# A change to a kernel

A Trainium2 kernel in raw Bass. Each change is traced through the code before it is run; then its result is given, and at the end why.

## The inputs

From the reference program:

~~~python
kernel_name = 'mk_xattn_ffn_d4_seqx_r8_a664a6'
~~~

The reference program's inputs, by name, type and shape:

~~~text
x: float32 [8, 128, 128]
ctx_1024: float32 [8, 128, 128]
mask_Bx1xSxS2_bk0: bool [8, 1, 128, 128]
L0_xattn_Wq: float32 [128, 128]
L0_xattn_Wk: float32 [128, 128]
L0_xattn_Wv: float32 [128, 128]
L0_xattn_Wo: float32 [128, 128]
L0_ffn_Ws: float32 [128, 8]
L0_ffn_bs: float32 [8]
L0_ffn_W1: float32 [8, 128, 512]
L0_ffn_b1: float32 [8, 512]
L0_ffn_W2: float32 [8, 512, 128]
L0_ffn_b2: float32 [8, 128]
L1_xattn_W_q: float32 [128, 128]
L1_xattn_W_k: float32 [128, 128]
L1_xattn_W_v: float32 [128, 128]
L1_xattn_W_proj: float32 [128, 128]
L1_xattn_b_proj: float32 [128]
L1_ffn_w_gate: float32 [384, 128]
L1_ffn_w_up: float32 [384, 128]
L1_ffn_w_down: float32 [128, 384]
L2_xattn_Wq: float32 [128, 128]
L2_xattn_bq: float32 [128]
L2_xattn_Wkv: float32 [128, 256]
L2_xattn_bkv: float32 [256]
L2_xattn_Wo: float32 [128, 128]
L2_xattn_bo: float32 [128]
L2_ffn_centroids: float32 [8, 128]
L2_ffn_ln_g: float32 [8, 128]
L2_ffn_ln_b: float32 [8, 128]
L2_ffn_W1: float32 [8, 128, 512]
L2_ffn_b1: float32 [8, 512]
L2_ffn_W2: float32 [8, 512, 128]
L2_ffn_b2: float32 [8, 128]
L3_xattn_Wq: float32 [16, 128, 8]
L3_xattn_bq: float32 [16, 8]
L3_xattn_Wk: float32 [16, 128, 8]
L3_xattn_bk: float32 [16, 8]
L3_xattn_Wv: float32 [16, 128, 8]
L3_xattn_bv: float32 [16, 8]
L3_xattn_Wo: float32 [128, 128]
L3_xattn_bo: float32 [128]
L3_ffn_routers: float32 [4, 128, 16]
L3_ffn_W1: float32 [16, 128, 512]
L3_ffn_W2: float32 [16, 512, 128]
~~~

## The kernel

This version passes the check below. Parts that the changes do not touch are left out, as marked.

~~~python
import concourse.bass as bass
from concourse import mybir
from contextlib import ExitStack
F32 = mybir.dt.float32
BF16 = mybir.dt.bfloat16
I32 = mybir.dt.int32
U32 = mybir.dt.uint32
U8 = mybir.dt.uint8
ALU = mybir.AluOpType
ACT = mybir.ActivationFunctionType
AX = mybir.AxisListType
P = 128
B = 8
D = 128
# ... lines 15 to 18 left out
KB = 4
PHASES = 2 * 8 + 3
F = 512
# ... lines 22 to 24 left out
E8, E16 = 8, 16
SB = 32
NS = P // SB
XG = 8
# ... lines 29 to 31 left out
NG = GS + GD
# ... lines 33 to 36 left out
RW = 2 * P + 4
PAD_ID = B * P
OLD = [B, NG, NG, NG]
FIRST = NG - 3
NT = 4
BITS = [26, 22, 18, 14, 10, 6, 2, 0]
# ... lines 43 to 65 left out
        self.layer, self.kind, self.E, self.nb = layer, kind, E, nb
        self.before, self.par = before, par
# ... lines 68 to 76 left out
def build(nc, a, out):
    ctx = ExitStack()
    with ctx:
# ... lines 80 to 82 left out
        def S(name):
            if name not in sems:
                sems[name] = ctx.enter_context(nc.semaphore(name))
            return sems[name]
# ... lines 87 to 89 left out
        xn = sb("xn", [P, B, D])
# ... lines 91 to 149 left out
        b2p = sb("b2p", [E8, D])
# ... lines 151 to 161 left out
        erev = sb("erev", [P, E16])
        c1 = sb("c1", [P, E16])
        blocks = sb("blocks", [P, E16 + 1])
        before = sb("before", [P, E16 + 1])
# ... lines 166 to 187 left out
        tok = sb("tok", [P, NG], I32)
# ... lines 189 to 193 left out
        hs = sb("hs", [P, F])
        hT = sb("hT", [P, F])
# ... lines 196 to 210 left out
        ohT = scr[0:E8, 1024:1024 + B * P]
# ... lines 212 to 228 left out
        rows = scr[:, 0:NG * RW].rearrange("p (g c) -> p g c", g=NG)
# ... lines 230 to 237 left out
        padded = sb("padded", [P, NG])
# ... lines 239 to 249 left out
        erevn = wqTf[:, NG * E16:2 * NG * E16].rearrange("p (b e) -> p b e", b=NG)
# ... lines 251 to 259 left out
        psum = ctx.enter_context(nc.psum_tensor("psum", [P, 8, 512], F32))
        bank = [psum[:, n, :] for n in range(8)]
# ... lines 262 to 280 left out
        def pool_attention(pool, L, tiles):
            n0 = B * L
            for i in tiles:
                if i == KB and L in OB:
                    pool.wait_ge(S("ld_bo"), 16 * 5)
                    pool.tensor_tensor(x[:, :, :], x[:, :, :], bo[:, OB[L], :].unsqueeze(1).to_broadcast([P, B, D]), ALU.add
                                       ).then_inc(S("x_biased"), 1)
                for c in range(2):
                    pool.wait_ge(S("k_copied"), 4 * L + 2 * (i // 4) + c + 1)
                    if i >= KB:
                        pool.wait_ge(S(f"weights_ps{c}"), n0 + i - KB + 1)
                    pool.tensor_tensor(Km[:, i % KB, c, :, :], KT[:, c, i, :].unsqueeze(1).to_broadcast([P, 2, P]),
                                       hmask2[:, :].unsqueeze(2).to_broadcast([P, 2, P]), ALU.mult
                                       ).then_inc(S(f"km_ready{c}"), 1)
# ... lines 295 to 298 left out
        def act_attention(act, L):
            n0 = B * L
            def copies(dst, src_sem, done, row, which):
                for n in which:
                    h, c = n // 2, n % 2
                    act.wait_ge(S(src_sem), 4 * L + n + 1)
                    act.activation(dst[:, c, 4 * h:4 * h + 4, :].rearrange("p b k -> p (b k)"), bank[4 + n],
                                   ACT.Identity, bias=bcol[:, row, c:c + 1]).then_inc(S(done), 1)
# ... lines 307 to 336 left out
        def tile_stats(dve, tiles, src):
            for b in tiles:
                last = dve.bn_stats(stats[:, b, :], src[:, b, :])
            return last
        def part_variance(dve, link, n, i, last):
            link(dve, last)
            for b in PARTS[n][i]:
                last = dve.bn_aggr(mv[:, b, :], stats[:, b, :])
            last.then_inc(S("var_ready"), 1)
# ... lines 346 to 356 left out
        def dve_values(dve, L):
            if L > 0:
                dve.wait_ge(S("ld_bo"), 16 * 5)
            for n in range(2):
# ... lines 361 to 363 left out
                if L in VB:
                    for b in range(4):
                        last = dve.tensor_tensor(dst[:, b], src[:, b],
                                                 bv[:, VB[L], :].rearrange("p (h d) -> p h d", h=H), ALU.add)
                else:
                    last = dve.tensor_copy(dst, src)
            last.then_inc(S("v_copied"), 1)
        def dve_attention(dve, link, L):
# ... lines 372 to 419 left out
            for i in range(B + 2):
# ... lines 421 to 431 left out
                if i >= B:
                    dve.wait_ge(S("x_res"), n0 + i - 2)
                    last = tile_stats(dve, [i - 3], x)
# ... lines 435 to 447 left out
                if 2 < i < B:
                    dve.wait_ge(S("x_res"), n0 + i - 2)
                    last = tile_stats(dve, [i - 3], x)
# ... lines 451 to 460 left out
            normalise_tiles(dve, n, 1, x, xn, PARTS[n][1])
        def unread(pe, b, n):
            for _ in range(n):
                pe.matmul(bank[b], identb[:, :], spareb, start=True, stop=True)
# ... lines 465 to 467 left out
        def pe_xnT(pe, m, ready, n):
            for b in range(B):
                if b == ENDED[0].stop:
                    unread(pe, 5, 5)
                pe.wait_ge(S(ready), n + b + 1)
                ins = pe.transpose(bank[b // 4][:, P * (b % 4):P * (b % 4) + P], xn[:, b, :], ident[:, :])
                if b % 4 == 3:
                    ins.then_inc(S("xnT_ps"), 1)
        def pe_attention(pe, L):
# ... lines 477 to 484 left out
            if L == 3:
                pe.wait_ge(S("y_ready"), M0.nb + M1.nb)
                pe.wait_ge(S("hT_copied"), M0.nb + M1.nb)
# ... lines 488 to 491 left out
            def phase(p, n):
# ... lines 493 to 508 left out
                if scoring:
                    for s in (n, n + 2):
                        rows = slice(32 * s, 32 * s + 32)
                        ins = pe.matmul(bank[2 * c + s // 2][:, 2 * P * n:2 * P * n + 2 * P], QT[rows, c, i, :],
                                        Km[rows, i % KB, c, :, :].rearrange("p v k -> p (v k)"),
# ... lines 514 to 516 left out
                if weighing:
                    for v in range(2):
                        for s in (1 - n, 3 - n):
                            rows = slice(32 * s, 32 * s + 32)
                            k = P * (2 * (1 - n) + v)
                            ins = pe.matmul(bank[WU + s // 2][:, k:k + P], Km[rows, j % KB, d, v, :], Qa[rows, d, :],
# ... lines 523 to 568 left out
            def turn_outputs(i):
# ... lines 570 to 572 left out
                elif i + 2 == B:
# ... lines 574 to 584 left out
            def turn(n):
                for b in HALVES[n]:
                    pe.wait_ge(S("xn_ready"), XR[L] + b + 1)
                    ins = pe.transpose(bank[6 * n][:, P * (b % 4):P * (b % 4) + P], xn[:, b, :], ident[:, :])
# ... lines 589 to 597 left out
                                wv[:, L, :], start=True, stop=True)
                if b % 4 == 3:
                    ins.then_inc(S("v_ps"), 1)
            if L == 1:
# ... lines 602 to 607 stand in the diff
            pe.wait_ge(S("k_copied"), 4 * L + 3)
            turn(1)
            pe.wait_ge(S("q_copied"), 4 * L + 1)
            phase(0, 0)
# ... lines 612 to 624 left out
            turn_maxima(0)
            phase(2, 1)
            for i in range(B):
                ahead = i + 1 < B
# ... lines 629 to 634 stand in the diff
                if i > 0:
                    attend(i - 1, 1)
                if i > 1:
                    out_project(i - 2)
                if i == 0 and L > 0:
                    unread(pe, 6, 4)
# ... lines 641 to 645 left out
                phase(2 * i + 4, 1)
                attend(i, 0)
                if ahead and L == 0:
                    turn_maxima(i + 1)
# ... lines 650 to 655 stand in the diff
            out_transpose(B - 2)
            if L == 0:
                pe.wait_ge(S("fill_ready"), 2)
            unread(pe, 0, 2)
            turn_outputs(B - 1)
            out_project(B - 2)
            unread(pe, 0, 4)
            out_transpose(B - 1)
            unread(pe, 0, 2)
            out_project(B - 1)
            unread(pe, 0, 3)
        def steps(nb, first, last, step):
            for j in range(first, last):
                step(j, j % 2, lambda d, j=j: 0 <= j + d < nb)
        def expert(eng, m, j):
            return j
        def pe_blocks(pe, m, pick):
            n0 = m.before
            w1, w2 = W1[m.layer], W2[m.layer]
            def tokens(j, p):
# ... lines 676 to 678 left out
                pe.transpose(bank[0][:, 0:P], xs[:, p, :], ident[:, :]).then_inc(S("xsT_ps"), 1)
            def hidden(j, p):
                e = expert(pe, m, j)
                pe.wait_ge(S("xsT_copied"), n0 + j + 1)
                pe.matmul(bank[1], xsT[:, p, :], w1[:, bass.ds(e * F, F)], start=True, stop=True
                          ).then_inc(S("h_ps"), 1)
            def transposes(j):
# ... lines 686 to 688 left out
                for c in range(FC):
                    ins = pe.transpose(bank[2][:, P * c:P * c + P], hs[:, P * c:P * c + P], ident[:, :])
                ins.then_inc(S("hT_ps"), 1)
            def combine(j, p):
                pe.wait_ge(S("y_ready"), n0 + j + 1)
# ... lines 694 to 697 left out
            def outputs(j, p):
                e = expert(pe, m, j)
                pe.wait_ge(S("hT_copied"), n0 + j + 1)
                if due(n0 + j):
                    pe.wait_ge(S("y_ready"), n0 + j)
                for c in range(FC):
                    ins = pe.matmul(bank[3][:, 0:D], hT[:, P * c:P * c + P], w2[:, bass.ds(e * F + P * c, D)],
# ... lines 705 to 719 left out
            steps(m.nb, -1, m.nb + 2, step)
        def act_blocks(act, m):
            n0 = m.before
            def hidden(j, p):
# ... lines 724 to 726 left out
                act.activation(hs[:, :], hb[:, :], ACT.Gelu_apprx_tanh).then_inc(S("h_ready"), 1)
# ... lines 728 to 730 left out
            steps(m.nb, -1, m.nb + 1, step)
        def dve_blocks(dve, link, m, hots, chosen):
            n0 = m.before
            def copy_hT(j):
# ... lines 735 to 737 left out
                dve.tensor_copy(hT[:, :], bank[2]).then_inc(S("hT_copied"), 1)
            def copy_xsT(j, p):
                dve.wait_ge(S("xsT_ps"), n0 + j + 1)
# ... lines 741 to 743 left out
            def hidden(j):
                e = expert(dve, m, j)
                dve.wait_ge(S("h_ps"), n0 + j + 1)
                bias = b1r[:, bass.ds(e, 1), :].rearrange("p a f -> p (a f)")
                if due(n0 + j):
                    dve.wait_ge(S("h_ready"), n0 + j)
                dve.tensor_tensor(hb[:, :], bank[1], bias, ALU.add).then_inc(S("hb_ready"), 1)
            def outputs(j, p):
                e = expert(dve, m, j)
                bias = b2r[:, e, :]
# ... lines 754 to 757 left out
                dve.tensor_scalar(oh[:, p, :], tokf, idxf[:, bass.ds(j, 1)], rv[:, bass.ds(j, 1)],
                                  ALU.is_equal, ALU.mult)
                dve.tensor_tensor(ys[:, p, :], bank[3][:, 0:D], bias, ALU.add).then_inc(S("y_ready"), 1)
# ... lines 761 to 773 left out
            steps(m.nb, -1, m.nb + 1, step)
# ... lines 775 to 797 left out
        def dve_softmax(dve, link, k, E, bias=None):
            v = lambda t: t[:, 0:B * E].rearrange("p (b e) -> p b e", b=B)
            dve.wait_ge(S("logits"), k.logits + 1)
            if bias is None:
                link(dve, dve.tensor_copy(lg[:, 0:B * E], bank[4][:, 0:B * E]))
            else:
                link(dve, dve.tensor_tensor(v(lg), v(bank[4]), bias.unsqueeze(1).to_broadcast([P, B, E]), ALU.add))
# ... lines 805 to 815 left out
        def pe_choice(pe):
            pe_xnT(pe, 1, "xn_ready", B)
            unread(pe, 5, 3)
# ... lines 819 to 829 left out
            ins.then_inc(S("late_ps"), 1)
            pe.wait_ge(S("tokens_numbered"), 2)
            pe.wait_ge(S("late_copied"), 5)
            for r in range(len(BITS)):
# ... lines 834 to 839 stand in the diff
            pe.wait_ge(S("late_copied"), 6)
            pe.wait_ge(S("pick_step"), 2)
            pe_prefix(pe, E16).then_inc(S("pick_ps"), 1)
            pe.wait_ge(S("tokens_numbered"), 3)
# ... lines 844 to 851 left out
            for e in range(3):
                pick(e)
                if e > 0:
                    unread(pe, 3, 4 * e)
            pe.wait_ge(S("sums_clear"), 1)
            pe_blocks(pe, M0, pick)
        def dve_choice(dve, link):
            dve_softmax(dve, link, M0, E8, bs8[:, :]).then_inc(S("probs"), 1)
            for r, bit in enumerate(BITS):
                dve.tensor_scalar(kv[:, r:r + 1], iotp[:, :], ROWS - 1 if r + 1 < len(BITS) else 3, bit,
                                  ALU.bitwise_and, ALU.logical_shift_left)
            link(dve, dve.memset(lowf[:, 0:1], 0.0))
            for r in range(WHOLE):
                last = dve.tensor_scalar(kvm[:, r:r + 1], kv[:, r + 1:r + 2], -2.0 ** BITS[r], None, ALU.add)
            link(dve, last)
            rows = psum[:, 6:8, :].rearrange("p a n -> p (a n)")
            digit = lambda r: bank[4 + r % 2][:, 400 + r:401 + r]
            dve.wait_ge(S("probsT"), 1)
            def test(r, limit):
                link(dve, dve.tensor_scalar(above, rows, limit.bitcast(F32), None, ALU.is_ge, ALU.add,
                                            accum_out=cnt[:, :]))
                dve.tensor_scalar(enough[:, :], cnt[:, :], CAP - 0.5, 0.25 if r + 1 == len(BITS) else 2.0 ** BITS[r],
                                  ALU.is_ge, ALU.mult).then_inc(S("enough"), 1)
            limit = kv[:, 0:1]
            for r in range(WHOLE):
                test(r, limit)
                if r > 0:
                    link(dve, dve.scalar_tensor_tensor(lowf[:, 0:1], digit(r - 1), -2.0 ** BITS[r - 1], lowf[:, 0:1], ALU.add, ALU.add))
# ... lines 880 to 885 left out
            link(dve, dve.scalar_tensor_tensor(lowf[:, 0:1], digit(r - 1), -2.0 ** BITS[r - 1], lowf[:, 0:1], ALU.add, ALU.add))
            link(dve, dve.tensor_scalar(lowf[:, 1:2], lowf[:, 0:1], -2.0 ** BITS[r], None, ALU.add))
# ... lines 888 to 890 left out
            for r in range(WHOLE + 1, len(BITS)):
                test(r, cand)
                if r + 1 < len(BITS):
                    link(dve, dve.tensor_tensor(base, low, kv[:, r + 1:r + 2], ALU.bitwise_or))
                dve.wait_ge(S("digit_ps"), r + 1)
                link(dve, dve.tensor_scalar(delta, digit(r), -2.0 ** BITS[r], None, ALU.add))
                if r + 1 < len(BITS):
# ... lines 898 to 902 left out
            over = ohb[:, 0:B * E16].rearrange("p (b g e) -> p b g e", b=B, g=2)
# ... lines 904 to 933 left out
            dve.wait_ge(S("combined"), M0.nb)
            def add(n):
                xv = x[:, 4 * n:4 * n + 4, :].rearrange("p b d -> p (b d)")
                dve.tensor_tensor(xv, xv, bank[6 + n], ALU.add).then_inc(S("x_combined"), 1)
                dve.wait_ge(S("x_combined"), n + 1)
            sum_and_normalise(dve, link, XL[1], add)
        def pool_choice(pool, link):
            def gather(j):
                p = j % 2
                if due(j - 1):
                    pool.wait_ge(S("xsT_ps"), j - 1)
                pool.indirect_dma_start(xs[:, p, :], None, xn_d[:, :], bass.IndirectOffsetOnAxis(idx[:, j:j + 1], 0)
# ... lines 946 to 966 left out
        def dve_quantised_weights(dve, link):
            v = wqr[:, :, :].rearrange("p n (k i) -> p (n k) i", i=32)
            wide = lambda t: t[:, :].unsqueeze(2).to_broadcast([P, 36, 32])
            flat = wqr[:, :, :].rearrange("p n k -> p (n k)")
# ... lines 971 to 975 left out
            link(dve, dve.tensor_scalar(flat, flat, WMAX, -WMAX - 1.0, ALU.min, ALU.max))
            link(dve, dve.tensor_scalar(flat, flat, MAGIC, MAGIC, ALU.add, ALU.subtract))
# ... lines 978 to 993 left out
        def act_later_weights(act):
            act.wait_ge(S("late_ps"), 1)
            for n, dst in enumerate((wq[:, 1, :, 0:DH], wk[:, 1, :, 0:DH])):
# ... lines 997 to 1006 left out
        def act_keep(act):
            act.wait_ge(S("late_ps"), 6)
            act.activation(keepT[:, :, :], psum[:, 2:4, :].rearrange("p a (b q) -> p (a b) q", b=4), ACT.Copy, scale=-1.0 / FILL, bias=1.0).then_inc(S("late_copied"), 1)
        def scale_of(k):
            return qs[:, k, :] if k < 3 else qo[:, k - 3, :]
        def dve_scale(dve, link, k, unit=None):
# ... lines 1013 to 1030 left out
        def dve_quantised(dve, link):
# ... lines 1032 to 1043 left out
            def row_max_products(which):
                for n in range(6):
                    dve.wait_ge(S("gu_ps"), 6 * which + n + 1)
                    c, k, h = GU[n] if which == 0 else GU[n // 2 + 3 * (n % 2)]
                    last = dve.tensor_reduce(rs[:, n:n + 1], bank[k], AX.X, ALU.max, apply_absolute_value=True)
# ... lines 1049 to 1058 left out
            for c in range(QC):
# ... lines 1060 to 1062 left out
                last = dve.tensor_reduce(rs[:, c:c + 1], v, AX.X, ALU.max, apply_absolute_value=True)
# ... lines 1064 to 1067 left out
            for c in range(QC):
# ... lines 1069 to 1076 left out
                last = dve.tensor_reduce(rs[:, c:c + 1], v, AX.X, ALU.max, apply_absolute_value=True)
# ... lines 1078 to 1084 left out
            def add(n):
                dve.wait_ge(S("down_ps"), n + 1)
                xv = x[:, 4 * n:4 * n + 4, :].rearrange("p b d -> p (b d)")
                dve.scalar_tensor_tensor(xv, bank[n], qw[:, 0:1], xv, ALU.mult, ALU.add).then_inc(S("x_quantised"), 1)
                dve.wait_ge(S("x_quantised"), n + 1)
            sum_and_normalise(dve, link, XL[2], add)
        def act_quantised(act):
# ... lines 1092 to 1099 left out
            for c in range(1, QC):
                act.activation(QG[:, c, :].rearrange("p (h n) -> p h n", h=2), psum[:, PAIRS[c], :], ACT.Identity,
                               scale=qg[:, 1:2], bias=magic).then_inc(S("gate2_taken"), 1)
            for c in range(QC):
# ... lines 1104 to 1112 left out
                act.activation(QV[:, c, :], QV[:, c, :], ACT.Relu, bias=unmagic).then_inc(S("gate_scaled"), 1)
            act.wait_ge(S("q_scale"), 3)
            for c in range(QC):
                act.activation(QU[:, c, :].rearrange("p (h n) -> p h n", h=2), psum[:, PAIRS[c], :], ACT.Identity,
                               scale=scale_of(2)[:, 1:2], bias=magic).then_inc(S("up_taken"), 1)
# ... lines 1118 to 1132 left out
            act.activation(QV[:, 2, :], QV[:, 2, :], ACT.Identity, bias=unmagic).then_inc(S("act_scaled"), 1)
            act.wait_ge(S("b2_folded_ps"), 1)
            act.activation(b2p[:, :], bank[6][0:E8, P:P + D], ACT.Copy).then_inc(S("b2_folded"), 1)
        def pool_quantised(pool):
            pool.memset(hT[:, :], 0.0).then_inc(S("b1z_clear"), 1)
            pool.memset(hs[:, :], 0.0).then_inc(S("b1z_clear"), 1)
# ... lines 1139 to 1147 left out
        def pe_quantised(pe):
# ... lines 1149 to 1201 left out
            unread(pe, 5, 4)
            turn_b1()
            unread(pe, 5, 4)
            fold_b2(range(E8 - 2))
            unread(pe, 5, 3)
            pe_scale(pe, 4)
            fold_b2(range(E8 - 2, E8))
            for c, n in ((0, 0), (0, 1), (1, 0), (2, 0), (1, 1), (2, 1)):
                if c == 0:
                    pe.wait_ge(S("o_whole"), n + 1)
                elif c == 1:
# ... lines 1213 to 1215 left out
                for b in HALVES[n]:
# ... lines 1217 to 1221 left out
        LAY = [M1] + MC
# ... lines 1223 to 1225 left out
        def chain_group(li, g):
            return LAY[li + 1].before + g
# ... lines 1228 to 1233 left out
        def rows_in(li, g):
            n = g // XG + 1
            if li >= 0:
                n += (NG - g % XG + XG - 1) // XG * li + (NG8 - g % XG + XG - 1) // XG
            return 16 * n
# ... lines 1239 to 1253 left out
        def sp_combined(sp):
            sp.wait_ge(S("rows_out"), 16 * NG8)
# ... lines 1256 to 1259 left out
        def sp_rows(sp, li):
            for g in range(NG):
                sp.wait_ge(S("y_ready"), chain_group(li, g) + 1)
                sp.dma_start(rows_to[li][P * g:P * g + P, :], rows[:, g, :]).then_inc(S("rows_stored"), 16)
        def act_stage(act, li, d):
# ... lines 1265 to 1267 left out
            if d >= len(W2d):
                act.wait_ge(S("y_ps"), chain_group(li, at(li, (d - len(W2d)) // 2)) + 1)
            for u, e in enumerate(staged_experts(mybir.EngineType.Activation, li, d)):
                ins = act.activation(W2d[d % len(W2d)][:, F * u:F * u + F], W2[k.layer][:, bass.ds(e * F, F)], ACT.Copy)
            ins.then_inc(S("w2_staged"), 1)
        def act_steps(act, li, hidden, outputs):
            nb = LAY[li + 1].nb
# ... lines 1275 to 1277 left out
            for t in range(nb + 2):
                if t < nb:
# ... lines 1280 to 1285 left out
        def act_routed(act):
            act_xnT(act, M1.xt)
            for n in range(2):
                act.wait_ge(S("ohT_ps"), n + 1)
                act.activation(ohT[:, 512 * n:512 * n + 512], bank[6 + n][0:E8, :], ACT.Copy).then_inc(S("ohT_copied"), 1)
            for n, dst in enumerate((hs, hT)):
                act.wait_ge(S("bias_ps"), n + 1)
                act.activation(dst[:, :], bank[6 + n], ACT.Copy).then_inc(S("bias_copied"), 1)
            act.wait_ge(S("ld_e2"), 16 * (1 + FC))
            def hidden(g):
                n = chain_group(-1, g)
# ... lines 1297 to 1300 left out
            def outputs(g):
                act.wait_ge(S("y_ps"), chain_group(-1, g) + 1)
                act.activation(ysg[:, g, :], bank[[5, 7][g % 2]][:, 0:D], ACT.Copy).then_inc(S("y_ready"), 1)
            act_steps(act, -1, hidden, outputs)
        def act_layer(act, li):
# ... lines 1306 to 1310 left out
            act.activation(lt[:, 0:nt * E16], lg[:, 0:nt * E16], ACT.Exp).then_inc(S("logits_exp"), 1)
# ... lines 1312 to 1314 left out
            def hidden(g):
                n = chain_group(li, g)
# ... lines 1317 to 1320 left out
            def outputs(g):
                act.wait_ge(S("y_ps"), chain_group(li, g) + 1)
                if g == 0:
                    act.wait_ge(S("wslot_ready"), li + 1)
                act.activation(rows[:, g, 0:D], bank[[5, 7][g % 2]][:, 0:D], ACT.Copy,
                               scale=wslot[:, ORDER[g]:ORDER[g] + 1]).then_inc(S("y_ready"), 1)
            act_steps(act, li, hidden, outputs if li < NT - 1 else None)
        def pool_routed(pool):
# ... lines 1329 to 1335 left out
            def gather(g):
                q = ORDER8[g]
                if g >= XG:
                    pool.wait_ge(S("xsT_ps"), chain_group(-1, g - XG) + 1)
                pool.indirect_dma_start(xsg[:, g % XG, :], None, xn_d[0:B * P + P, :],
                                        bass.IndirectOffsetOnAxis(rowi[:, q:q + 1], 0)
                                        ).then_inc(S(f"rows_in{g % XG}"), 16)
            def scatter(g):
                q = ORDER8[g]
                pool.wait_ge(S("y_ready"), chain_group(-1, g) + 1)
                pool.indirect_dma_start(yb_d[:, :], bass.IndirectOffsetOnAxis(tok[:, q:q + 1], 0),
# ... lines 1347 to 1364 stand in the diff
            pool.wait_ge(S("group1_ready"), k.route + 1)
            pool.tensor_tensor(fromg[:, 0:nt, 0, :], groupn[:, 0:nt, :],
                               offs[:, min(li, 1), 0:nt].unsqueeze(2).to_broadcast([P, nt, NG]), ALU.mult
                               ).then_inc(S("tokg_ready"), 1)
            pool.wait_ge(S("rowi_ready"), k.route + 1)
            if li == 0:
                pool.wait_ge(S("xn_stored"), 64)
            else:
# ... lines 1373 to 1405 stand in the diff
            sf, gr = slotf[:, 0:nt], group[:, 0:nt]
            rows_more = blocks[:, 1:E + 1]
            link(dve, dve.tensor_scalar(rows_more, totals, float(SB), (SB + 1) / 2, ALU.max, ALU.subtract))
# ... lines 1409 to 1411 left out
            link(dve, dve.scalar_tensor_tensor(v(lg), v(rank), OWN + SB, over(c1), ALU.is_ge, ALU.mult))
# ... lines 1413 to 1425 left out
        def dve_stage(dve, li, d):
# ... lines 1427 to 1429 left out
            if d >= len(W1d):
                dve.wait_ge(S("h_ps"), chain_group(li, at(li, (d - len(W1d)) // 2)) + 1)
            if li == 0 and d == 2:
                dve.wait_ge(S("xn_stored"), 64)
            for u, e in enumerate(staged_experts(mybir.EngineType.DVE, li, d)):
                if li < 0:
                    dve.tensor_copy(nbd[:, d // 2, :, 2 * (d % 2) + u:2 * (d % 2) + u + 1], nb1[:, :, bass.ds(e, 1)])
                ins = dve.tensor_copy((W1d if li < 0 else W1x)[d % len(W1d)][:, F * u:F * u + F], W1[k.layer][:, bass.ds(e * F, F)])
# ... lines 1438 to 1440 left out
        def dve_routed(dve, link):
# ... lines 1442 to 1445 left out
            normalise_tiles(dve, 6, 0, xn, xn2, range(B))
# ... lines 1447 to 1450 left out
            link(dve, dve.tensor_tensor(v(lg), v(lg), erev[:, 0:E].unsqueeze(1).to_broadcast([P, B, E]), ALU.mult))
# ... lines 1452 to 1465 left out
            dve.tensor_copy(tok[:, :], bank[4][:, 256:256 + NG]).then_inc(S("tok_ready"), 1)
# ... lines 1467 to 1470 left out
            def copy_xsT(g):
                n = chain_group(-1, g)
                dve.wait_ge(S("xsT_ps"), n + 1)
# ... lines 1474 to 1481 left out
            def copy_hT(g):
                n = chain_group(-1, g)
# ... lines 1484 to 1494 left out
            for t in range(k.nb + 1):
                if t > 0:
                    copy_hT(t - 1)
                if t + 1 < k.nb:
                    copy_xsT(t + 1)
# ... lines 1500 to 1506 stand in the diff
                h = slice(4 * n, 4 * n + 4)
                link(dve, dve.tensor_tensor(x[:, h, :], x[:, h, :], yt[:, h, :], ALU.add))
            sum_and_normalise(dve, link, XL[3], add)
        def dve_choose(dve, link, li, part, tiles):
            E, n, b0 = E16, len(tiles), tiles[0]
# ... lines 1512 to 1518 left out
            if li == 0:
                reversed_ids = erev[:, :].unsqueeze(1).to_broadcast([P, n, E])
            else:
                dve.wait_ge(S("pads_marked"), li)
                reversed_ids = erevn[:, b0:b0 + n, :]
            link(dve, dve.scalar_tensor_tensor(cut(ranked), cut(lg), TIE, reversed_ids, ALU.is_ge, ALU.mult))
            link(dve, dve.tensor_reduce(best.unsqueeze(2), cut(ranked), AX.X, ALU.max))
            return dve.scalar_tensor_tensor(cut(ohb), wide, E16 + 0.5, cut(ranked), ALU.min, ALU.is_equal)
        def dve_layer(dve, link, li):
            k = LAY[li + 1]
            nt = OLD[li]
            E = E16
# ... lines 1531 to 1535 left out
            def copy_xsT(g):
                n = chain_group(li, g)
                dve.wait_ge(S("xsT_ps"), n + 1)
# ... lines 1539 to 1541 left out
            def copy_hT(g):
                n = chain_group(li, g)
# ... lines 1544 to 1547 left out
            def sum_output(g):
                dve.wait_ge(S("y_ps"), chain_group(li, g) + 1)
                dve.scalar_tensor_tensor(rows[:, g, 0:D], bank[[5, 7][g % 2]][:, 0:D], wslot[:, ORDER[g]:ORDER[g] + 1],
                                         rows[:, g, D:2 * D], ALU.mult, ALU.add).then_inc(S("y_ready"), 1)
            if li == 0:
                last = dve_choose(dve, link, li, 0, range(B))
            else:
# ... lines 1555 to 1557 left out
                last = dve_choose(dve, link, li, 1, range(FIRST, NG))
            last.then_inc(S("onehot"), 1)
# ... lines 1560 to 1573 left out
            with nc.allow_low_precision(reason="the sum of two whole numbers, written as a row's number"):
# ... lines 1575 to 1589 left out
            for t in range(k.nb + 1):
                if t > 0:
                    copy_hT(t - 1)
                if t + 1 < k.nb:
# ... lines 1594 to 1599 left out
                if t > 2:
                    if li < NT - 1:
# ... lines 1602 to 1607 left out
            if li == NT - 1:
                for g in range(NG - 2, NG):
                    sum_output(g)
        def pe_hidden(pe, li, g):
            n = chain_group(li, g)
# ... lines 1613 to 1622 left out
        def pe_turn_hidden(pe, li, g):
            n = chain_group(li, g)
# ... lines 1625 to 1630 left out
        def pe_outputs(pe, li, g):
            n = chain_group(li, g)
# ... lines 1633 to 1635 left out
            if g > 1:
                pe.wait_ge(S("y_ready"), n - 1)
                if 0 <= li < NT - 1:
# ... lines 1639 to 1646 left out
        def pe_tokens(pe, li, g, buffer):
            pe.wait_ge(S(f"rows_in{g % XG}"), rows_in(li, g))
            pe.wait_ge(S("xsT_copied"), chain_group(li, g))
            pe.transpose(bank[0][:, 0:P], buffer, ident[:, :]).then_inc(S("xsT_ps"), 1)
        def pe_routed(pe):
            k = M1
            for n in range(2):
                for b in range(4 * n, 4 * n + 4):
                    if b == ENDED[0].stop:
                        unread(pe, 5, 9)
                    pe.wait_ge(S("xn_ready"), 5 * B + b + 1)
                    ins = pe.transpose(bank[n][:, P * (b % 4):P * (b % 4) + P], xn[:, b, :], ident[:, :])
# ... lines 1659 to 1665 stand in the diff
                                identb[:, :], start=True, stop=True)
# ... lines 1667 to 1678 stand in the diff
                pe.matmul(bank[4][:, 256:256 + NG], identb[:, :], blank[:, n, :], start=n == 0, stop=False)
            for b in range(B):
                for n in range(2):
# ... lines 1682 to 1688 stand in the diff
                if t < k.nb:
                    pe_hidden(pe, -1, t)
                if 0 < t <= k.nb:
                    pe_turn_hidden(pe, -1, t - 1)
                if t + 1 < k.nb:
                    pe_tokens(pe, -1, t + 1, xsg[:, (t + 1) % XG, :])
                if t > 1:
                    pe_outputs(pe, -1, t - 2)
        def pe_layer(pe, li):
            k = LAY[li + 1]
            nt = OLD[li]
            E = E16
            def turn_rows(g):
                n = chain_group(li, g)
                pe.wait_ge(S("y_ready"), n + 1)
                pe.transpose(bank[[5, 7][g % 2]][:, P:2 * P], rows[:, g, 0:D], ident[:, :]).then_inc(S("yT_ps"), 1)
# ... lines 1705 to 1712 left out
            if li == 0:
                for n in range(2):
                    for b in range(4 * n, 4 * n + 4):
                        pe.wait_ge(S("xn_ready"), 8 * B + b + 1)
                        ins = pe.transpose(bank[n][:, P * (b % 4):P * (b % 4) + P], xn[:, b, :], ident[:, :])
                    ins.then_inc(S("xnT_ps"), 1)
                pe.wait_ge(S("ld_rw16"), 16)
                unread(pe, 5, 3)
                pe_logits(pe, k, rw16[:, 0, :], E)
                unread(pe, 6, 10)
            else:
                unread(pe, 6, 6)
# ... lines 1725 to 1733 left out
            unread(pe, 6, 18)
            pe.wait_ge(S("tokg_ready"), k.route + 1)
            numbers = bank[4][:, 256:256 + 2 * NG]
            pe.matmul(numbers, identb[:, :], zrow[:, min(li, 1), :], start=True, stop=False)
            for b in range(nt):
                if b % (nt // 2) == 0:
                    pe.wait_ge(S("lane1_ready"), lanes_due(li, b))
                ins = pe.matmul(numbers, lanen[:, :, b], fromg[:, b, :, :].rearrange("p n g -> p (n g)"),
                                start=False, stop=b == nt - 1)
            ins.then_inc(S("tok_ps"), 1)
            unread(pe, 6, 14)
# ... lines 1745 to 1752 left out
            more = li < NT - 1
            pe_tokens(pe, li, 0, rows[:, 0, 0:D])
            for t in range(NG + 1):
# ... lines 1756 to 1759 left out
                if t + 1 < NG:
                    pe_tokens(pe, li, t + 1, rows[:, t + 1, 0:D])
# ... lines 1762 to 1787 left out
        def _(sp):
# ... lines 1789 to 1799 left out
            for n, k in enumerate(["w_gate", "w_up"]):
# ... lines 1801 to 1808 left out
            for n, k in enumerate(["W_q", "W_k", "W_v", "W_proj"]):
                sp.dma_start(wraw[:, 6 + n, :], a["L1_xattn_" + k]).then_inc(S("ld_wt"), 16)
            for n, k in enumerate(["ln_g", "ln_b", "centroids"]):
# ... lines 1812 to 1823 left out
            for n, k in enumerate(["L1_xattn_b_proj", "L2_xattn_bo", "L3_xattn_bo"]):
# ... lines 1825 to 1837 left out
            sp.dma_start(xn_d[B * P:B * P + P, :], hT[:, 0:D]).then_inc(S("spare_cleared"), 16)
# ... lines 1839 to 1841 left out
            with nc.allow_non_contiguous_dma(reason="the numbers beside each row"):
                sp.dma_start(xr_d[0:B * P, 2 * D:RW].rearrange("(b p) c -> p b c", p=P), ids[:, :, :]).then_inc(S("spare_cleared"), 16)
            sp.wait_ge(S("xn_ready"), 2 * B)
            sp.dma_start(xn_d[0:B * P, :].rearrange("(b p) d -> p b d", p=P), xn[:, :, :]).then_inc(S("xn_stored"), 16)
# ... lines 1846 to 1848 left out
            sp.wait_ge(S("y_ready"), M0.nb)
            sp.dma_start(W1[3].rearrange("p (e f) -> p e f", e=E16), a["L3_ffn_W1"].rearrange("e d f -> d e f")
# ... lines 1851 to 1854 left out
            for c in range(FC):
                sp.dma_start(W2[3].rearrange("p (e c d) -> p e c d", e=E16, c=FC)[:, :, c, :],
                             a["L3_ffn_W2"][:, P * c:P * c + P, :].rearrange("e p d -> p e d")).then_inc(S("ld_e3"), 16)
            sp.wait_ge(S("xn_ready"), 9 * B)
            for n, t in enumerate((xn, x)):
                sp.dma_start(xr_d[0:B * P, D * n:D * n + D].rearrange("(b p) d -> p b d", p=P), t[:, :, :]
                             ).then_inc(S("xn_stored"), 16)
            for li in range(NT - 1):
                sp_rows(sp, li)
            sp.wait_ge(S("rows_out"), 16 * (NG8 + NG))
        @block.gpsimd
        def _(pool):
# ... lines 1867 to 1888 left out
            link(pool, pool.affine_select(out=hmask[:, :], in_=hmask[:, :], compare_op=ALU.is_ge, fill=0.0, base=0,
                                          pattern=[[-ROWS, HC]], channel_multiplier=1))
            link(pool, pool.affine_select(out=hmask[:, :], in_=hmask[:, :], compare_op=ALU.is_ge, fill=0.0,
# ... lines 1892 to 1898 left out
            pool.memset(hT[:, :], 0.0).then_inc(S("zero"), 1)
# ... lines 1900 to 1902 left out
                                          pattern=[[1, P]], channel_multiplier=-1))
            pool.tensor_scalar(erev[:, :], iot[:, 0:E16], -1.0, float(E16), ALU.mult, ALU.add)
            pool.tensor_copy(lanes[:, :], iot[:, :])
# ... lines 1906 to 1911 stand in the diff
            pool.memset(blocks[:, 0:1], 0.0)
            pool.tensor_scalar(own[:, :], identb[:, :], OWN, None, ALU.mult)
            pool.memset(ohb[:, :], 0.0)
            pool.memset(padrow[:, 0:2 * D], 0.0)
            pool.memset(padrow[:, 2 * D:RW], float(PAD_ID))
            for n, spare_rows in enumerate((B * P, NG * P)):
# ... lines 1918 to 1920 left out
            link(pool, pool.tensor_scalar(tiles[:, :], iot[:, 0:B], float(P), None, ALU.mult))
            link(pool, pool.tensor_scalar(ids[:, :, :], tiles[:, :].unsqueeze(2).to_broadcast([P, B, RW - 2 * D]), row[:, 0:1], None,
                                          ALU.add))
# ... lines 1924 to 1931 stand in the diff
                    pool.wait_ge(S("xn_ready"), XR[L] + B)
                pool_attention(pool, L, range(first, B))
                if L == 0:
# ... lines 1935 to 1949 left out
                if L == 3:
                    for li in range(NT):
                        pool_layer(pool, link, li)
        @block.scalar
        def _(act):
            act.dma_start(x[:, :, :], a["x"].rearrange("b p d -> p b d")).then_inc(S("ld_x"), 16)
            for n, k in enumerate(["L0_xattn_Wq", "L0_xattn_Wk"]):
# ... lines 1957 to 1963 left out
            for L in range(4):
# ... lines 1965 to 1975 left out
                if L == 3:
                    for li in range(NT):
                        act_layer(act, li)
        @block.vector
        def _(dve):
            link = Link(S("dve_step"))
            dve.wait_ge(S("ld_x"), 16)
            for L in range(4):
                if L == 0:
                    part_variance(dve, link, 0, 0, tile_stats(dve, range(B), x))
                    normalise_tiles(dve, 0, 0, x, xn, range(B))
# ... lines 1987 to 1993 left out
                if L == 2:
                    dve.wait_ge(S("xn_ready"), 6 * B)
                    part_variance(dve, link, 6, 0, tile_stats(dve, range(B), xn))
                    dve_routed(dve, link)
                if L == 3:
                    for li in range(NT):
                        dve_layer(dve, link, li)
        @block.tensor
        def _(pe):
# ... lines 2003 to 2016 left out
            for L in range(4):
# ... lines 2018 to 2026 left out
                if L == 3:
                    for li in range(NT):
                        pe_layer(pe, li)
XL = [0, 2, 4, 7]
HALVES = [range(0, 4), range(4, 8)]
ENDED = [range(0, 6), range(6, 8)]
PARTS = [[range(B)], ENDED, HALVES, ENDED, HALVES, ENDED, [range(B)], HALVES, ENDED]
# ... lines 2034 to 2052 left out
~~~

## The check

Each version is built for the chip and then run in the instruction-level simulator with its race detector on. The run must end, and the outputs must be finite and agree with the reference within bounds. A version can fail by a data race, a semaphore race, a deadlock, NaN or inf, wrong values, a read of memory that it has not written, or a refusal by the build. The simulator fills memory that was never written with NaN and refuses most reads of bytes that still belong to an earlier tile.

## Change 1, to the kernel above

~~~diff
--- before.py
+++ after.py
@@ -602,6 +602,8 @@
                 pe.wait_ge(S("x_combined"), 2)
             for n in range(2, 4):
                 project(wk, ctxT, n).then_inc(S("k_ps"), 1)
+            if L == 3:
+                unread(pe, 0, 16)
             turn(0)
             queries(0)
             queries(1)
@@ -629,6 +631,8 @@
                 phase(2 * i + 3, 0)
                 if ahead and L == 0:
                     mask_zeros(i + 1, 0)
+                if i == B - 1 and L == 1:
+                    unread(pe, 0, 4)
                 if i > 1:
                     out_transpose(i - 2)
                 phase(2 * i + 3, 1)
@@ -650,6 +654,8 @@
                 if i == 0 and L > 0:
                     pe.wait_ge(S("qa_ready"), n0 + 2)
                     unread(pe, 7, 2)
+                if i == B - 1 and L == 1:
+                    unread(pe, 0, 2)
                 if i > 0:
                     turn_outputs(i - 1)
             attend(B - 1, 1)
@@ -834,6 +840,8 @@
                 pe.wait_ge(S("enough"), r + 1)
                 pe.matmul(bank[4 + r % 2][:, 400 + r:401 + r], same[:, :], enough[:, :], start=True, stop=True
                           ).then_inc(S("digit_ps"), 1)
+                if r + 1 < len(BITS):
+                    unread(pe, 0, 4)
             pe.wait_ge(S("pick_step"), 1)
             pe.transpose(bank[4][:, P:2 * P], low.bitcast(F32).to_broadcast([P, P]), ident[:, :]
                          ).then_inc(S("pick_ps"), 1)
@@ -1347,18 +1355,19 @@
                                         ysg[:, g, :], None).then_inc(S("rows_out"), 16)
             for g in range(XG):
                 gather(g)
-            flat = lambda t: t.rearrange("p b d -> p (b d)")
-            pool.tensor_tensor(flat(x[:, :, :]), flat(x[:, :, :]), flat(xn[:, :, :]), ALU.add).then_inc(S("x_plus"), 1)
-            pool.wait_ge(S("x_plus"), 1)
-            for n, bias in enumerate((hs, hT)):
-                pool.wait_ge(S("bias_copied"), n + 1)
-                xv = flat(x[:, 4 * n:4 * n + 4, :])
-                pool.tensor_tensor(xv, xv, bias[:, :], ALU.add).then_inc(S("x_plus"), 1)
+            def plus(n):
+                xv, xnv = (t[:, 4 * (n % 2):4 * (n % 2) + 4, :].rearrange("p b d -> p (b d)") for t in (x, xn))
+                if n > 1:
+                    pool.wait_ge(S("x_plus"), n - 1)
+                    pool.wait_ge(S("bias_copied"), n - 1)
+                pool.tensor_tensor(xv, xv, (xnv, xnv, hs[:, :], hT[:, :])[n], ALU.add).then_inc(S("x_plus"), 1)
             pool.wait_ge(S("tok_ready"), k.route + 1)
             for g in range(k.nb):
                 scatter(g)
                 if g + XG < k.nb:
                     gather(g + XG)
+                elif g < k.nb - XG + 4:
+                    plus(g - (k.nb - XG))
         def pool_layer(pool, link, li):
             k = LAY[li + 1]
             nt = OLD[li]
@@ -1373,33 +1382,44 @@
                 pool.wait_ge(S("rows_stored"), 16 * NG * li)
             def gather(g):
                 q = ORDER[g]
-                if g >= XG:
-                    pool.wait_ge(S("xsT_ps"), chain_group(li, g - XG) + 1)
+                if g >= 4:
+                    pool.wait_ge(S("xsT_ps"), chain_group(li, g - 4) + 1)
                 pool.indirect_dma_start(rows[:, g, :], None, rows_from[li][:, :],
                                         bass.IndirectOffsetOnAxis(rowi[:, q:q + 1], 0)
                                         ).then_inc(S(f"rows_in{g % XG}"), 16)
+            def numbers(g0):
+                for g in range(g0, g0 + 4):
+                    pool.wait_ge(S(f"rows_in{g % XG}"), rows_in(li, g))
+                link(pool, pool.tensor_copy(tok[:, g0:g0 + 4], rows[:, g0:g0 + 4, 2 * D]))
+            def scatter(g):
+                pool.wait_ge(S("y_ready"), chain_group(li, g) + 1)
+                pool.indirect_dma_start(out.rearrange("b p d -> (b p) d"), bass.IndirectOffsetOnAxis(tok[:, g:g + 1], 0),
+                                        rows[:, g, 0:D], None, bounds_check=B * P - 1, oob_is_err=False
+                                        ).then_inc(S("rows_out"), 16)
+            last = li == NT - 1
             for g in range(NG):
                 if g == 2:
                     pool.wait_ge(S("w3_ready"), li + 1)
                     pool.tensor_tensor(wg[:, 0:nt, :, :], groupn[:, 0:nt, :].unsqueeze(3).to_broadcast([P, nt, NG, 3]),
                                        w3[:, 0:nt, :].unsqueeze(2).to_broadcast([P, nt, NG, 3]), ALU.mult
                                        ).then_inc(S("wg_ready"), 1)
+                if last and g == 8:
+                    numbers(0)
                 gather(g)
+                if last and g >= 8:
+                    scatter(g - 8)
+            if last:
+                numbers(4)
+                numbers(8)
+                for g in range(4, NG):
+                    scatter(g)
+                return
             for g in range(NG - XG, NG):
                 pool.wait_ge(S(f"rows_in{g % XG}"), rows_in(li, g))
-            if li < NT - 1:
-                link(pool, pool.tensor_scalar(padded[:, :], rows[:, :, 2 * D], PAD_ID - 0.5, 100.0, ALU.is_ge, ALU.mult))
-                pool.tensor_tensor(erevn, erev[:, :].unsqueeze(1).to_broadcast([P, NG, E16]),
-                                   padded[:, :].unsqueeze(2).to_broadcast([P, NG, E16]), ALU.add
-                                   ).then_inc(S("pads_marked"), 1)
-                return
-            link(pool, pool.tensor_copy(tok[:, :], rows[:, :, 2 * D]))
-            tokens_out = out.rearrange("b p d -> (b p) d")
-            for g in range(NG):
-                pool.wait_ge(S("y_ready"), chain_group(li, g) + 1)
-                pool.indirect_dma_start(tokens_out, bass.IndirectOffsetOnAxis(tok[:, g:g + 1], 0),
-                                        rows[:, g, 0:D], None, bounds_check=B * P - 1, oob_is_err=False
-                                        ).then_inc(S("rows_out"), 16)
+            link(pool, pool.tensor_scalar(padded[:, :], rows[:, :, 2 * D], PAD_ID - 0.5, 100.0, ALU.is_ge, ALU.mult))
+            pool.tensor_tensor(erevn, erev[:, :].unsqueeze(1).to_broadcast([P, NG, E16]),
+                               padded[:, :].unsqueeze(2).to_broadcast([P, NG, E16]), ALU.add
+                               ).then_inc(S("pads_marked"), 1)
         def dve_slots(dve, link, nt, E, rank, totals):
             v = lambda t: t[:, 0:nt * E].rearrange("p (b e) -> p b e", b=nt)
             over = lambda t: t[:, 0:E].unsqueeze(1).to_broadcast([P, nt, E])
@@ -1500,7 +1520,7 @@
                 for d in range(2, 2 * GD):
                     if ready[d] == t:
                         dve_stage(dve, -1, d)
-            dve.wait_ge(S("x_plus"), 3)
+            dve.wait_ge(S("x_plus"), 4)
             dve_values(dve, 3)
             def add(n):
                 dve.wait_ge(S(f"yt_ld{n}"), 16)
@@ -1659,7 +1679,7 @@
                 ins.then_inc(S("xnT_ps"), 1)
             unread(pe, 5, 3)
             pe_logits(pe, k, rw[:, 1, :], E8)
-            unread(pe, 2, 4)
+            unread(pe, 2, 20)
             pe_counts(pe, k, E8)
             for b in range(B):
                 ins = pe.matmul(bank[6 + b // 4][0:E8, P * (b % 4):P * (b % 4) + P], ohb[:, E8 * b:E8 * b + E8],
@@ -1667,12 +1687,13 @@
                 if b % 4 == 3:
                     ins.then_inc(S("ohT_ps"), 1)
             pe.wait_ge(S("b2_folded"), 1)
-            for b in range(B):
-                pe.wait_ge(S("ohT_copied"), b // 4 + 1)
-                ins = pe.matmul(bank[6 + b // 4][:, P * (b % 4):P * (b % 4) + P], ohT[:, P * b:P * b + P], b2p[:, :],
-                                start=True, stop=True)
-                if b % 4 == 3:
-                    ins.then_inc(S("bias_ps"), 1)
+            def biases(n):
+                pe.wait_ge(S("ohT_copied"), n + 1)
+                for b in HALVES[n]:
+                    ins = pe.matmul(bank[6 + n][:, P * (b % 4):P * (b % 4) + P], ohT[:, P * b:P * b + P], b2p[:, :],
+                                    start=True, stop=True)
+                ins.then_inc(S("bias_ps"), 1)
+            biases(0)
             pe.wait_ge(S("lane1_ready"), 1)
             pe.wait_ge(S("tokg_ready"), k.route + 1)
             for n in range(2):
@@ -1682,7 +1703,8 @@
                     ins = pe.matmul(bank[4][:, 256:256 + NG], lane1[:, :, b], tokg[:, b, n, :],
                                     start=False, stop=b == B - 1 and n == 1)
             ins.then_inc(S("tok_ps"), 1)
-            unread(pe, 2, 8)
+            biases(1)
+            unread(pe, 2, 6)
             pe.wait_ge(S("bias_copied"), 2)
             pe_tokens(pe, -1, 0, xsg[:, 0, :])
             for t in range(k.nb + 2):
@@ -1906,6 +1928,7 @@
             pool.tensor_scalar(groups[:, :], iot[:, 0:NG], OWN / P - GS, None, ALU.add)
             pool.tensor_scalar(far[:, :], iot[:, 0:E16], -float(SB), float(SB * (E16 - 1)), ALU.mult, ALU.add)
             pool.tensor_copy(row[:, :], iotp[:, :])
+            pool_attention(pool, 0, range(KB))
             pool.tensor_scalar(blank[:, 0, :], iot[:, 0:NG], float(P), float(B * P), ALU.mult, ALU.add)
             pool.tensor_copy(blank[:, 1, :], iotp[:, 0:1].to_broadcast([P, NG]))
             pool.tensor_scalar(jrow[:, :], iot[0:1, 0:NB], float(SB), None, ALU.mult)
@@ -1924,8 +1947,9 @@
             pool.tensor_scalar(tiles[:, :], iot[:, 0:B], float(P), OWN - P * (B + GS), ALU.mult, ALU.add
                                ).then_inc(S("consts"), 1)
             for L in range(4):
-                first = 1 if L == 3 else 0
-                pool_attention(pool, L, range(first))
+                first = [KB, 0, 0, 1][L]
+                if L > 0:
+                    pool_attention(pool, L, range(first))
                 if L > 0:
                     for i in range(2):
                         pool_rstd(pool, link, XL[L], i)
~~~

### Trace

1. The hunks in order.
 - pe_attention: `unread(pe, 0, 16)` at L == 3 before `turn(0)`. Bank 0.
 - Loop i == 7, L == 1: `unread(pe, 0, 4)` and `unread(pe, 0, 2)`. Bank 0.
 - pe_choice: `unread(pe, 0, 4)` after each digit but the last. Bank 0.
 - pool_routed: the x additions become `plus(0..3)`, placed between scatters. x, xn, hs, hT, `x_plus`, `bias_copied`.
 - pool_layer: gather waits on g-4, not g-8; the last layer's `tok` is copied in three parts of 4 and scatters 0..3 move among the gathers. rows, tok, `rows_in*`, `y_ready`, `rows_out`.
 - dve_routed: `x_plus` target 3 becomes 4.
 - pe_routed: 20 unread products, biases split, second half after `tok_ps`. Banks 2, 6, 7, ohT.
 - Pool constants: `pool_attention(pool, 0, range(KB))` moves ahead of blank, jrow, blocks and ohb; `first = [KB, 0, 0, 1][L]`.

2. Bank 0 at L == 3. The first printed writer afterwards is `turn(0)`, into `bank[6 * n]` with n = 0. It waits for `xn_ready`; the new products do not. Who may still read bank 0? The routed stage put token transposes there, read by DVE's copy_xsT. In the DVE loop, t = nb-2 runs `copy_xsT(nb-1)`, and t = nb runs `copy_hT(nb-1)`, so a completed last hT copy follows every xsT copy. PE has `pe.wait_ge(S("hT_copied"), M0.nb + M1.nb)` at L == 3, ahead of this point. The Trainium skill's page "ScalarE/VectorE queues are strict FIFO" (PSUM page) supports that order. Could the L3 values lie in bank 0 when DVE's `dve_values` reads them? Their bank is left out. At L == 0 `turn(0)` has no printed wait on `v_copied`, which argues against bank 0 but does not prove it.

3. Bank 0 at i == 7, L == 1. Scores go to `bank[2 * c + s // 2]`: c = 0 uses banks 0 and 1. PHASES = 19 gives scoring phases 0..15 and three more for weighing. Tile 7, c = 0 is phase 14. The first new group follows phase(17, 0), which weighs with Qa of a late phase; a product with Qa cannot start until the scores behind it have been read. No scoring is left to be damaged. The exact wait is left out. After the loop `unread(pe, 0, 2)` already writes that bank.

4. Bank 0 among the digits. Before the loop PE waits for `late_copied` 5; the logits needed the xnT copies out of banks 0 and 1. DVE's tests read `psum[:, 6:8, :]` and the digits banks 4 and 5. `act_keep` reads banks 2 and 3. Nothing printed reads bank 0 during r = 0..6.

5. `plus`. With nb = NG8, g = nb-8 gives plus(0), up to g = nb-5 giving plus(3), as `g < k.nb - XG + 4`. plus(0): x half 0 += xn, x_plus 1. plus(1): half 1, x_plus 2. plus(2) waits x_plus 1 and bias_copied 1, adds hs into half 0, x_plus 3. plus(3) waits 2 and 2, adds hT into half 1, x_plus 4. Could x_plus 1 come from plus(1)? Both are on one in-order queue and the wait stands before plus(2); count 1 means plus(0) has finished, and count 2 both. Halves match `xv = flat(x[:, 4 * n...])` of the old form.

6. Does the delay of x_plus close a cycle? DVE waits for 4 after its whole loop, t up to nb. Pool needs y_ready only through group nb-5 first, made by PE and ACT, with DVE copies already issued. No cycle. xn is next rewritten by sum_and_normalise, after that wait. Whether a left-out line waits on x_plus or reuses hs or hT cannot be seen.

7. Biases. `biases(0)` waits ohT_copied 1 and writes bank 6; `biases(1)` waits ohT_copied 2 and writes bank 7, previously read by that same ACT copy. bias_ps counts 1, then 2. ACT now holds at bias_ps 2 until after tok_ps. Do the token numbers need ACT in between? In act_routed nothing but the two ohT copies stands before the bias copies, and lane1_ready and tokg_ready come from elsewhere: tokg from Pool, on group1_ready. No printed cycle.

8. ohT is `scr[0:E8, 1024:1024 + B * P]`, and its second half is now read after tok_ps. Gathers into xsg may run by then, if rowi depends on tok_ps. xsg holds 8 × 128 = 1024 columns; ohT beginning at 1024 would fit it lying just below, but xsg's place is left out. ysg is written by ACT after bias_ps 2, hence after the ohT reads.

9. Gathers. numbers(0), (4), (8) imply NG = 12. gather(4) waits for xsT_ps of group 0, gather(11) of group 7. wg_ready is issued at g == 2, before the first block. PE's token g-4 needs no gather later than that group's, so progress holds. No increment can be mistaken.

10. Last layer trips. g = 8: numbers(0) waits groups 0..3, copies tok[:, 0:4] with a link, gather(8), scatter(0) waits y_ready of group 0. g = 9: gather(9), scatter(1). g = 11: gather(11), scatter(3). Can scatter(2) starve gather(11)? y_ready of group 2 comes from sum_output(2), a few turns in, needing tokens only to about 6 or 7; gathers 0..10 are out. Then numbers(4), numbers(8): rows_in4..7 and second counts of rows_in0..3, all 12 gathers covered. Scatters 4..11 follow: 12 in all, so `16 * (NG8 + NG)` holds.

11. tok bytes. The copies of columns 4..11 do not touch columns 0..3 that scatters 0..3 still read. The routed scatters' reads of tok ended before `rows_out` 16·NG8 was seen by SP, whose later rows_stored gate layer 3. Column 2·D of rows is written by gathers alone; sum_output writes 0:D. For li < 3 the loop over 4..11 still precedes padded.

12. Moved constants. pool_attention(0, 0..3) has no weights_ps wait, as i < KB, and waits k_copied up to 2. Pool then holds back blank, ohb and the last increment of `consts` until the first half of K is copied. Would the K path need `consts`? It needs ident, the weights and ctxT; those waits are left out. The later call runs range(4, 8), so each tile is issued once and km_ready keeps its order.

13. Weighing. No printed line gives a failure. Riskiest are the late read of ohT by `biases(1)` and the early attention call before the last increment of `consts`; both rest partly on left-out lines. The new last-layer schedule closes through the `rows_in` waits in numbers and `y_ready` in scatter. The forecast is a pass, with some doubt kept for a race or a deadlock in the hidden lines.

Verdict before the run: it passes the check (chance of passing: 77 in 100).

### Result

The version passed the check. It also gave the right result on a Trainium2 chip.

## Why change 1 passed

A near version failed with a data race:

~~~text
PsumBankConflict: PSUM bank conflict (core 0): PE WRITE(psum) and the earlier Activation READ(psum) both use PSUM bank 3, partitions 0-31, and nothing orders them: the earlier instruction is Activation instruction #62 and engine PE is only synchronized with Activation instructions through #61.
Prior Instruction I-1097 : ACT Activation wait:S[late_ps]>=6 out=[dt.bfloat16@lanesx_set:[[1536, 128], [1, 1024]]] in=[dt.float32@psum_set+1024:[[4096, 128], [1, 1024]], 1, 0.0000000000000000000000000000007888609052210118, 0] func=ActivationFunctionType.Copy  update:S[late_copied]++1
[cut]
~~~

From that version to this one:

~~~diff
--- before.py
+++ after.py
@@ -842,5 +842,5 @@
                           ).then_inc(S("digit_ps"), 1)
                 if r + 1 < len(BITS):
-                    unread(pe, 3, 4)
+                    unread(pe, 0, 4)
             pe.wait_ge(S("pick_step"), 1)
             pe.transpose(bank[4][:, P:2 * P], low.bitcast(F32).to_broadcast([P, P]), ident[:, :]
~~~

The unread products placed among the digits write bank 0; the digit products themselves write banks 4 and 5. `act_keep` reads `psum[:, 2:4, :]`, banks 2 and 3, after `late_ps` 6, and adds one to `late_copied`. PE enters the digit loop having waited for `late_copied` 5 only; `pe.wait_ge(S("late_copied"), 6)` stands after the loop. A product into bank 3 inside the loop is therefore unordered against that copy.

The near version had exactly this, `unread(pe, 3, 4)`. Its message names a PE write and the Activation read waiting `late_ps>=6`, in bank 3, with PE synchronised through #61 while the copy is #62. The input starts at element 1024 and runs 1024 elements, which is banks 2 and 3.

What holds the passing version is the bank in `unread(pe, 0, 4)`. Printed users during the loop are banks 4 and 5 for the digits, 6 and 7 for the tests, and 2 and 3 for the mask copy. Bank 0's earlier readers, the xnT copies among them, are likely covered by the wait for `late_copied` 5 and by waits in left-out lines.

The missing order comes from the code, and the refusal from the message. The Trainium skill's PSUM page says two engines on one bank and quadrant at once collide, and reads can return wrong data.

The other hunks passed, partly on left-out waits.

The trace in hindsight. Step 4 met the deciding place: it listed banks 2 and 3 for `act_keep` and found no reader of bank 0. It did not note that `late_copied` 6 is awaited only after the loop, and the last step ranked other accesses as riskiest.

Step 7 is false where it says "nothing but the two ohT copies stands before the bias copies": `act_xnT(act, M1.xt)` also stands there, first in `act_routed`. The conclusion survives. Step 2 calls "ScalarE/VectorE queues are strict FIFO" a page; it is a statement on the PSUM page, and the order it gives is right.

The result settles the doubts of steps 2, 3, 8 and 12 for the simulator, and shows no deadlock in steps 6, 7 and 10. Step 3 on Qa, step 8 on the place of xsg, step 10 on "about 6 or 7" and the bank of the values in step 2 rested on left-out lines or a guess.

To carry over. When filler products that nobody reads are added to a PE stream, list every other engine's reads and writes of the chosen PSUM bank and find the wait that PE has already passed at that point; a wait placed after the loop orders nothing inside it.
